# A change to a kernel

A Trainium2 kernel in raw Bass. Each change is traced through the code before it is run; then its result is given, and at the end why.

## The inputs

The reference program's inputs, by name, type and shape:

~~~text
x: float32 [16, 64, 512]
ctx_4096: float32 [16, 64, 512]
L0_attn_Wqkv: float32 [1536, 512]
L0_attn_q_ln_w: float32 [512]
L0_attn_q_ln_b: float32 [512]
L0_attn_k_ln_w: float32 [512]
L0_attn_k_ln_b: float32 [512]
L0_attn_Wout: float32 [512, 512]
L0_xattn_Wq: float32 [4096, 512]
L0_xattn_Wk: float32 [1024, 512]
L0_xattn_Wv: float32 [1024, 512]
L0_xattn_Wd: float32 [512, 4096]
L0_ffn_W_gate: float32 [512, 8]
L0_ffn_b_gate: float32 [8]
L0_ffn_W_e: float32 [8, 512, 512]
L0_ffn_b_e: float32 [8, 512]
~~~

## The kernel

This version passes the check below. Parts that the changes do not touch are left out, as marked.

~~~python
from contextlib import ExitStack
import concourse.bass as bass
from concourse import mybir
F32 = mybir.dt.float32
F32R = mybir.dt.float32r
I32 = mybir.dt.int32
ALU = mybir.AluOpType
ACT = mybir.ActivationFunctionType
AX = mybir.AxisListType
P = 128
B, S, D = 16, 64, 512
TOK = B * S
NT = TOK // P
C = D // P
NH, HD = 32, 16
HPC = P // HD
G, HG, DK = 8, 4, 128
HALF = TOK // 2
TH = NT // 2
E = 8
CLIP = 8.0
EPS = 1e-5
SLOTS = 8
RING = 5
RSQRT_MAGIC = 1597463007.0
RSQRT_OPS = 2 + 3 * 3
class Chain:
    def __init__(self, eng, sem, base):
        self.eng, self.sem, self.base, self.k = eng, sem, base, 0
    def link(self, ins):
        self.k += 1
        ins.then_inc(self.sem, 1)
        self.eng.wait_ge(self.sem, self.base + self.k)
def wait(eng, sem, value):
    if not isinstance(value, int) or value > 0:
        eng.wait_ge(sem, value)
def products(nc, out, lhs, rhs, start=True, stop=True):
    (lh, ll), (rh, rl) = lhs, rhs
    nc.tensor.matmul(out, ll, rh, start=start, stop=False)
    nc.tensor.matmul(out, lh, rl, start=False, stop=False)
    return nc.tensor.matmul(out, lh, rh, start=False, stop=stop)
def rsqrt(nc, chain, var, y, t):
    chain.link(nc.vector.tensor_scalar(var, var, EPS, None, ALU.add))
    chain.link(nc.vector.tensor_scalar(y.bitcast(I32), var.bitcast(I32), -0.5, RSQRT_MAGIC, ALU.mult, ALU.add))
    for _ in range(3):
        chain.link(nc.vector.tensor_tensor(t, y, y, ALU.mult))
        chain.link(nc.vector.scalar_tensor_tensor(t, t, -0.5, var, ALU.mult, ALU.mult))
        chain.link(nc.vector.scalar_tensor_tensor(y, t, 1.5, y, ALU.add, ALU.mult))
def self_attention(nc, top, nt, x_rows, x_cols, w_qkv, w_out, ln_cols, alibi_bias, head_rows, ctx_cols, w_q):
    with ExitStack() as ctx:
        def sb(name, shape, dt=F32):
            return ctx.enter_context(nc.sbuf_tensor(name, shape, dt))
        def split(name, shape):
            return sb(name + "_hi", shape, F32R), sb(name + "_lo", shape, F32R)
        def sem(name):
            return ctx.enter_context(nc.semaphore(name))
        x_tok, ident = top["x_tok"], top["ident"]
        raw, wqkv = top["raw"], top["big"]
        wout = split("wout", [P, C, D])
        xt_raw = sb("xt_raw", [P, C, P])
        xt = split("xt", [P, C, P])
        qk_tok = sb("qk_tok", [P, 2, D])
        qk_col = sb("qk_col", [P, 2, C, P])
        k_col = sb("k_col", [P, 2, C, P])
        v_tok = sb("v_tok", [P, 2, D])
        qz = split("qz", [P, C, 2, P])
        kblk = [a[:].rearrange("p c (b h t) -> p c b h t", b=2, h=HPC) for a in top["xt"]]
        v_pair = sb("v_pair", [P, NH // 2, 2, 2, 2, HD], F32R)
        probs = sb("probs", [P, NH, S])
        pt = split("pt", [P, 2, HPC // 2, P])
        att = sb("att", [P, D])
        ot = split("ot", [P, C, P])
        bias = sb("alibi", [P, NH, S])
        heads = sb("heads", [P, HPC])
        lnp = sb("lnp", [P, 4, C])
        st6 = sb("st6", [P, 2, 6])
        mv = sb("mv", [P, 2, 2])
        rstd = sb("rstd", [P, 2])
        tmp2 = sb("tmp2", [P, 2])
        mx = sb("mx", [P, NH])
        den = sb("den", [P, NH])
        def ps(name):
            return ctx.enter_context(nc.psum_tensor(name, [P, D], F32))
        R = [ps("aR0"), ps("aR1")]
        SC = [ps("aS0"), ps("aS1")]
        T = [ps("aT0"), ps("aT1")]
        O, Y = ps("aO"), ps("aY")
        OY = [O, Y]
        raw_in = [sem(f"raw_in{i}") for i in range(SLOTS)]
        w_hi = sem("w_hi")
        w_lo = [sem("w_lo_dve"), sem("w_lo_pool")]
        x_in, par_in = sem("x_in"), sem("par_in")
        xt_in, xt_hi, xt_lo = sem("xt_in"), sem("xt_hi"), sem("xt_lo")
        zeroed, ident_z, ident_in = sem("zeroed"), sem("ident_z"), sem("ident_in")
        qkv_done = sem("qkv_done")
        clipped = sem("clipped")
        v_swapped = sem("v_swapped")
        qk_normed = sem("qk_normed")
        qt_done, kt_done = sem("qt_done"), sem("kt_done")
        q_affine, k_affine = sem("q_affine"), sem("k_affine")
        qz_hi, qz_lo = sem("qz_hi"), sem("qz_lo")
        k_hi, k_split = sem("a_k_hi"), sem("k_split")
        kblk_hi, kblk_lo = sem("kblk_hi"), sem("kblk_lo")
        v_hi, v_lo = sem("a_v_hi"), sem("a_v_lo")
        scores_done = sem("scores_done")
        masked = sem("masked")
        row_max = sem("row_max")
        shifted = sem("shifted")
        exp_done = sem("exp_done")
        summed, inverse = sem("summed"), sem("inverse")
        pt_done = sem("pt_done")
        pt_hi, pt_lo = sem("pt_hi"), sem("pt_lo")
        pv_done = sem("pv_done")
        att_out = sem("att_out")
        att_scaled, att_done = sem("att_scaled"), sem("att_done")
        ot_hi, ot_lo = sem("ot_hi"), sem("ot_lo")
        y_done, y_added = sem("y_done"), sem("y_added")
        later_hi, later_lo = sem("later_hi"), sem("later_lo")
        step_n = sem("a_step_n")
        def v_heads(b, h):
            return v_tok[h * S:(h + 1) * S, int(h != b), :].rearrange("p (r g d) -> p r g d", g=2, d=HD)[:, :, h, :]
        def v_place(part, b, h):
            return v_pair[h * S:(h + 1) * S, :, part, b, h, :]
        block = ctx.enter_context(nc.Block())
        NU = 3 * C + C
        LATER = 2 * C + HG
        BANKS = R + SC
        EARLY = range(NT - 2)
        LATER_AT = {NT - 2: range(0, 4), NT - 1: range(4, 9), NT: range(9, LATER)}
        def weight(n):
            return (wqkv, n) if n < 3 * C else (wout, n - 3 * C)
        @block.sync
        def _(sp):
            sp.dma_start(xt_raw[:], x_cols[0]).then_inc(xt_in, 16)
            for n in range(NU):
                if n >= SLOTS:
# ... lines 137 to 143 stand in the diff
            sp.dma_start(x_tok[:].rearrange("p (t d) -> p t d", t=NT), x_rows).then_inc(x_in, 16)
            def swap_v(n):
                sp.wait_ge(clipped, 3 * n + 3)
                for h in range(2):
                    sp.dma_start(v_tok[h * S:(h + 1) * S, 1, :],
                                 v_tok[(1 - h) * S:(2 - h) * S, 0, :]).then_inc(v_swapped, 16)
            def load_x(n):
                sp.wait_ge(xt_hi, n)
                sp.wait_ge(xt_lo, n)
                sp.dma_start(xt_raw[:], x_cols[n]).then_inc(xt_in, 16)
            def load_later(m):
                src = ctx_cols[m // 2, m % 2] if m < 2 * C else w_q[0, m - 2 * C]
                sp.dma_start(raw[:, m % SLOTS, :], src).then_inc(raw_in[m % SLOTS], 16)
            load_x(1)
            swap_v(0)
            for m in range(SLOTS):
                sp.wait_ge(w_lo[m % 2], (NU - SLOTS + m) // 2 + 1)
                load_later(m)
            with sp.Fori(2, NT) as n:
                load_x(n)
                swap_v(n - 1)
            swap_v(NT - 1)
            for m in range(SLOTS, LATER):
                sp.wait_ge(later_lo, m - SLOTS + 1)
                load_later(m)
        @block.tensor
        def _(pe):
            def project(n, js):
                pe.wait_ge(xt_hi, n + 1)
                pe.wait_ge(xt_lo, n + 1)
                for j in js:
                    wait(pe, clipped, 3 * n + max(j - 1, 0))
                    if isinstance(n, int):
                        for m in range(2):
                            pe.wait_ge(w_lo[m], C * (j + 1) // 2)
# ... lines 179 to 195 left out
            def scores(i, cs):
                if 0 in cs:
                    pe.wait_ge(qz_hi, i + 1)
                    pe.wait_ge(qz_lo, i + 1)
                    pe.wait_ge(kblk_hi, i + 1)
                for c in cs:
                    pe.wait_ge(kblk_lo, 4 * i + c + 1)
                    wait(pe, masked, 4 * i + max(c - 1, 0))
                    for b in range(2):
                        last = products(nc, SC[c % 2][:, :], [a[:, c, b, :] for a in qz],
                                        [a[:, c, b, :, :] for a in kblk], start=(b == 0), stop=(b == 1))
                    last.then_inc(scores_done, 1)
# ... lines 208 to 223 left out
                    pe.wait_ge(v_hi, i + 1)
                    pe.wait_ge(v_lo, 2 * i + 2)
                if c == 1:
                    wait(pe, y_added, i)
                wait(pe, att_out, 4 * i + c - 1)
                for j in range(HPC // 2):
                    cols = OY[c % 2][:, j * P:(j + 1) * P]
                    v = v_pair[:, HPC // 2 * c + j, :, :, :, :]
                    nc.tensor.matmul(cols, pt[1][:, c % 2, j, :], v, start=True, stop=False)
                    last = nc.tensor.matmul(cols, pt[0][:, c % 2, j, :], v, start=False, stop=True)
                last.then_inc(pv_done, 1)
            def turn_att(i):
                pe.wait_ge(att_scaled, i + 1)
                pe.wait_ge(pt_lo, 4 * i + 4)
                for c in range(C):
                    last = nc.tensor.transpose(T[0][:, c * P:(c + 1) * P], att[:, c * P:(c + 1) * P], ident[:])
                last.then_inc(att_done, 1)
            def project_out(i):
                pe.wait_ge(ot_hi, i + 1)
                pe.wait_ge(ot_lo, i + 1)
                pe.wait_ge(att_out, 4 * i + 4)
                for c in range(C):
                    last = products(nc, Y[:, :], [a[:, c, :] for a in ot], [a[:, c, :] for a in wout],
# ... lines 247 to 255 stand in the diff
                if one:
                    turn_q(i + 1)
                if before:
                    project_out(i - 1)
                if two:
                    project(i + 2, (0,))
                turn_probs(i, 0, one)
                turn_probs(i, 1, one)
                if two:
                    project(i + 2, (1,))
                weigh(i, 0)
                turn_probs(i, 2, one)
                weigh(i, 1)
                turn_probs(i, 3, one)
                if two:
                    project(i + 2, (2,))
                weigh(i, 2)
                weigh(i, 3)
            pe.wait_ge(ident_in, 1)
            project(0, range(3))
            turn_k(0)
            turn_q(0)
            project(1, range(3))
            for m in range(2):
                pe.wait_ge(w_lo[m], NU // 2)
# ... lines 281 to 283 left out
            step(NT - 2, two=False)
            step(NT - 1, one=False, two=False)
# ... lines 286 to 291 left out
        def _(act):
# ... lines 293 to 342 left out
            def later(ms):
                for m in ms:
                    act.wait_ge(raw_in[m % SLOTS], 16 * ((NU + m) // SLOTS) + 16)
                    if m == 0:
                        act.wait_ge(qkv_done, 3 * NT)
                    nc.scalar.activation(wqkv[0][:, m, :], raw[:, m % SLOTS, :], ACT.Copy).then_inc(later_hi, 1)
            def step(i, before=True, one=True, two=True):
# ... lines 350 to 352 left out
                if two:
# ... lines 354 to 360 left out
                if not two:
# ... lines 362 to 368 left out
                        spread_k(i + 1, (2 * c, 2 * c + 1))
                if one:
                    spread_v(i + 1)
            split_x(0)
            for n in range(NU):
                act.wait_ge(raw_in[n % SLOTS], 16 * (n // SLOTS) + 16)
                w, at = weight(n)
                nc.scalar.activation(w[0][:, at, :], raw[:, n % SLOTS, :], ACT.Copy).then_inc(w_hi, 1)
            act.wait_ge(par_in, 48)
            act.wait_ge(zeroed, 3)
            split_x(1)
            affine(0, 1)
            split_k(0)
            affine(0, 0)
            spread_q(0)
            spread_k(0, range(HPC))
            spread_v(0)
            step(0, before=False)
            with act.Fori(1, NT - 2) as i:
                step(i)
            step(NT - 2, two=False)
            step(NT - 1, one=False, two=False)
            later(LATER_AT[NT])
            att_hi(NT - 1)
            nt.split_hi(act, EARLY, BANKS)
        @block.vector
        def _(dve):
            STEPS_N = 2 + RSQRT_OPS
            def clip(n, item, dst):
                dve.wait_ge(qkv_done, 3 * n + item + 1)
                nc.vector.tensor_scalar(dst, R[item % 2][:, :], CLIP, -CLIP, ALU.min, ALU.max).then_inc(clipped, 1)
            def clip_v(n):
                wait(dve, v_hi, n)
                wait(dve, v_lo, 2 * n)
                clip(n, 2, v_tok[:, 0, :])
            def clip_q(n):
                wait(dve, qt_done, n)
                clip(n, 0, qk_tok[:, 0, :])
            def stats(n):
                wait(dve, kt_done, n)
                clip(n, 1, qk_tok[:, 1, :])
                chain = Chain(dve, step_n, STEPS_N * n)
                dve.wait_ge(clipped, 3 * n + 2)
                for j in range(2):
                    last = nc.vector.bn_stats(st6[:, j, :], qk_tok[:, j, :])
                chain.link(last)
                nc.vector.memset(tmp2[:], 0.0)
                for j in range(2):
                    last = nc.vector.bn_aggr(mv[:, j, :], st6[:, j, :])
                chain.link(last)
                return chain
            def norm(n):
                for j in range(2):
                    last = nc.vector.tensor_scalar(qk_tok[:, j, :], qk_tok[:, j, :], mv[:, j, 0:1], rstd[:, j:j + 1],
                                                   ALU.subtract, ALU.mult)
                last.then_inc(qk_normed, 1)
            def k_lo(n):
                dve.wait_ge(k_hi, n + 1)
                wait(dve, kblk_lo, 4 * n)
                nc.vector.tensor_tensor(k_col[:, 1, :, :].bitcast(F32R), qk_col[:, 1, :, :], k_col[:, 0, :, :],
                                        ALU.subtract).then_inc(k_split, 1)
            def half(f):
                return slice(f * NH // 2, (f + 1) * NH // 2)
            def mask(i, cs):
                if 0 in cs:
                    wait(dve, pt_done, 4 * i)
                for c in cs:
                    dve.wait_ge(scores_done, 4 * i + c + 1)
                    hs = slice(HPC * c, HPC * (c + 1))
                    nc.vector.scalar_tensor_tensor(probs[:, hs, :], SC[c % 2][:, :].rearrange("p (h k) -> p h k", k=S),
                                                   HD ** -0.5, bias[:, hs, :], ALU.mult, ALU.add).then_inc(masked, 1)
                    if c % 2 == 1:
                        f = c // 2
                        dve.wait_ge(masked, 4 * i + c + 1)
                        nc.vector.tensor_reduce(mx[:, half(f)], probs[:, half(f), :], AX.X, ALU.max).then_inc(row_max, 1)
            def sums(i, f):
                if f == 0:
                    wait(dve, att_scaled, i)
                dve.wait_ge(exp_done, 2 * i + f + 1)
                nc.vector.tensor_reduce(den[:, half(f)], probs[:, half(f), :], AX.X, ALU.add).then_inc(summed, 1)
            def invert(i):
                dve.wait_ge(summed, 2 * i + 2)
                nc.vector.reciprocal(den[:], den[:]).then_inc(inverse, 1)
            def probs_lo(i, c):
                dve.wait_ge(pt_hi, 4 * i + c + 1)
                nc.vector.tensor_tensor(pt[1][:, c % 2, :, :].rearrange("p j t -> p (j t)"), T[1 - c % 2][:, :],
                                        pt[0][:, c % 2, :, :].rearrange("p j t -> p (j t)").bitcast(F32),
                                        ALU.subtract).then_inc(pt_lo, 1)
            def gather(i, c):
# ... lines 458 to 460 left out
                for b in range(2):
                    rows = slice(b * S, (b + 1) * S)
                    parts = OY[c % 2][rows, :].rearrange("p (j x b gd) -> p j b gd x", x=2, b=2, gd=2 * HD)[:, :, b, :, :]
                    last = nc.vector.tensor_reduce(att[rows, c * P:(c + 1) * P].rearrange("p (j gd) -> p j gd", gd=2 * HD),
                                                   parts, AX.X, ALU.add)
                last.then_inc(att_out, 1)
            def att_lo(i):
                dve.wait_ge(ot_hi, i + 1)
                nc.vector.tensor_tensor(ot[1][:].rearrange("p c t -> p (c t)"), T[0][:, :],
                                        ot[0][:].rearrange("p c t -> p (c t)").bitcast(F32),
                                        ALU.subtract).then_inc(ot_lo, 1)
            def add_out(i):
                dve.wait_ge(y_done, i + 1)
                rows = x_tok[:, bass.ds(i * D, D)]
                nc.vector.tensor_tensor(rows, Y[:, :], rows, ALU.add).then_inc(y_added, 1)
            def step(i, before=True, one=True, two=True):
                mask(i, (0, 1))
                if before:
                    att_lo(i - 1)
                mask(i, (2, 3))
                if one:
                    clip_v(i + 1)
                    k_lo(i + 1)
                else:
                    nt.stats(dve, EARLY)
                sums(i, 0)
                if before:
                    add_out(i - 1)
                if two:
                    clip_q(i + 2)
                probs_lo(i, 0)
                probs_lo(i, 1)
                sums(i, 1)
                invert(i)
                if two:
                    chain = stats(i + 2)
                gather(i, 0)
                probs_lo(i, 2)
                gather(i, 1)
                probs_lo(i, 3)
                if two:
                    rsqrt(nc, chain, mv[:, :, 1], rstd[:], tmp2[:])
                    norm(i + 2)
                elif not one:
# ... lines 505 to 515 stand in the diff
            clip_v(0)
            dve.wait_ge(zeroed, 3)
            k_lo(0)
            clip_q(1)
            rsqrt(nc, stats(1), mv[:, :, 1], rstd[:], tmp2[:])
            norm(1)
            dve.wait_ge(par_in, 48)
            dve.wait_ge(x_in, 16)
            step(0, before=False)
            with dve.Fori(1, NT - 2) as i:
                step(i)
            step(NT - 2, two=False)
            step(NT - 1, one=False, two=False)
            nt.norm(EARLY)
            att_lo(NT - 1)
            nt.split_lo(dve, EARLY, BANKS)
            add_out(NT - 1)
        @block.gpsimd
        def _(pool):
            def split_x(n):
                pool.wait_ge(xt_hi, n + 1)
                nc.gpsimd.tensor_tensor(xt[1][:], xt_raw[:], xt[0][:].bitcast(F32), ALU.subtract).then_inc(xt_lo, 1)
            def spread_k(n):
                pool.wait_ge(k_split, n + 1)
                wait(pool, scores_done, 4 * n)
                for c in range(C):
                    k = k_col[:, 1, c, :].rearrange("p (b t) -> p b t", b=2).unsqueeze(2)
                    nc.gpsimd.tensor_tensor(kblk[1][:, c, :, :, :], k.broadcast_to([P, 2, HPC, S]),
                                            heads[:].unsqueeze(1).unsqueeze(3).broadcast_to([P, 2, HPC, S]),
                                            ALU.mult).then_inc(kblk_lo, 1)
            def spread_q(n):
                pool.wait_ge(qz_hi, n + 1)
                for b in range(2):
                    cols = slice(b * S, (b + 1) * S)
                    last = nc.gpsimd.tensor_tensor(qz[1][:, :, b, cols], qk_col[:, 0, :, cols],
                                                   qz[0][:, :, b, cols].bitcast(F32), ALU.subtract)
                last.then_inc(qz_lo, 1)
            def spread_v(n):
                pool.wait_ge(v_hi, n + 1)
                if isinstance(n, int) and n == 0:
                    pool.wait_ge(kblk_lo, 4)
                else:
                    pool.wait_ge(att_scaled, n)
                for h in range(2):
                    for b in range(2):
                        last = nc.gpsimd.tensor_tensor(v_place(1, b, h), v_heads(b, h),
                                                       v_place(0, b, h).bitcast(F32), ALU.subtract)
                    last.then_inc(v_lo, 1)
                    pool.wait_ge(v_lo, 2 * n + h + 1)
            def shift(i, f):
                hf = slice(f * NH // 2, (f + 1) * NH // 2)
                v = probs[:, hf, :]
                pool.wait_ge(row_max, 2 * i + f + 1)
                nc.gpsimd.tensor_tensor(v, v, mx[:, hf].unsqueeze(2).broadcast_to([P, NH // 2, S]),
                                        ALU.subtract).then_inc(shifted, 1)
            def scale(i):
                pool.wait_ge(inverse, i + 1)
                pool.wait_ge(att_out, 4 * i + 4)
                v = att[:].rearrange("p (h d) -> p h d", d=HD)
                nc.gpsimd.tensor_tensor(v, v, den[:].unsqueeze(2).broadcast_to([P, NH, HD]),
                                        ALU.mult).then_inc(att_scaled, 1)
            def later(ms):
                for m in ms:
                    pool.wait_ge(later_hi, m + 1)
                    nc.gpsimd.tensor_tensor(wqkv[1][:, m, :], raw[:, m % SLOTS, :], wqkv[0][:, m, :].bitcast(F32),
                                            ALU.subtract).then_inc(later_lo, 1)
            def step(i, one=True, two=True):
                spread_v(i)
                shift(i, 0)
                if two:
                    split_x(i + 2)
                shift(i, 1)
                if one:
                    spread_k(i + 1)
                    spread_q(i + 1)
                if not two:
                    later(LATER_AT[i])
                scale(i)
            nc.gpsimd.memset(ident[:], 0.0).then_inc(ident_z, 1)
            pool.wait_ge(ident_z, 1)
            nc.gpsimd.affine_select(out=ident[:], in_=ident[:], compare_op=ALU.not_equal, fill=1.0, base=0,
                                    pattern=[[-1, P]], channel_multiplier=1).then_inc(ident_in, 1)
            split_x(0)
            for n in range(1, NU, 2):
                pool.wait_ge(w_hi, n + 1)
                w, at = weight(n)
                nc.gpsimd.tensor_tensor(w[1][:, at, :], raw[:, n % SLOTS, :], w[0][:, at, :].bitcast(F32),
                                        ALU.subtract).then_inc(w_lo[1], 1)
                if n < 7:
                    a = (qz[0], qz[1], v_pair)[n // 2]
                    nc.gpsimd.memset(a[:].bitcast(F32), 0.0).then_inc(zeroed, 1)
            split_x(1)
            pool.wait_ge(zeroed, 3)
            pool.wait_ge(par_in, 48)
            spread_q(0)
            spread_k(0)
            step(0)
            with pool.Fori(1, NT - 2) as i:
                step(i)
            step(NT - 2, two=False)
            step(NT - 1, one=False, two=False)
            later(LATER_AT[NT])
class NormTurn:
    def __init__(self, nc, ctx, name, top):
        self.nc, self.x_tok, self.ident, self.xt = nc, top["x_tok"], top["ident"], top["xt"]
        def sb(part, shape):
            return ctx.enter_context(nc.sbuf_tensor(name + part, shape, F32))
        self.st6, self.mv = sb("_st6", [P, NT, 6]), sb("_mv", [P, NT, 2])
        self.rstd, self.tmp = sb("_rstd", [P, NT]), sb("_tmp", [P, NT])
        self.step, self.normed, self.turned, self.hi, self.lo = [
            ctx.enter_context(nc.semaphore(name + part)) for part in ("_step", "_normed", "_turned", "_hi", "_lo")]
# ... lines 627 to 629 left out
    def stats(self, dve, ts):
        nc, chain = self.nc, Chain(dve, self.step, self.steps)
        for t in ts:
            last = nc.vector.bn_stats(self.st6[:, t, :], self.row(t))
        chain.link(last)
        for t in ts:
            last = nc.vector.bn_aggr(self.mv[:, t, :], self.st6[:, t, :])
        chain.link(last)
        self.steps += chain.k
    def invert(self, dve, ts):
        chain, cols = Chain(dve, self.step, self.steps), slice(ts[0], ts[-1] + 1)
        rsqrt(self.nc, chain, self.mv[:, cols, 1], self.rstd[:, cols], self.tmp[:, cols])
        self.steps += chain.k
    def norm(self, ts):
        for t in ts:
            self.nc.vector.tensor_scalar(self.row(t), self.row(t), self.mv[:, t, 0:1], self.rstd[:, t:t + 1],
                                         ALU.subtract, ALU.mult).then_inc(self.normed, 1)
# ... lines 647 to 660 left out
    def split_lo(self, dve, ts, banks):
        for t in ts:
            dve.wait_ge(self.hi, t + 1)
            self.nc.vector.tensor_tensor(self.xt[1][:, :, t * P:(t + 1) * P],
                                         banks[t % len(banks)][:, :].rearrange("p (c t) -> p c t", c=C),
                                         self.xt[0][:, :, t * P:(t + 1) * P].bitcast(F32),
                                         ALU.subtract).then_inc(self.lo, 1)
def cross_attention(nc, top, nt, nt2, w_q, w_kv, w_d, causal_bias, w_e):
    with ExitStack() as ctx:
        def sb(name, shape, dt=F32):
            return ctx.enter_context(nc.sbuf_tensor(name, shape, dt))
        def split(name, shape):
            return sb(name + "_hi", shape, F32R), sb(name + "_lo", shape, F32R)
        def sem(name):
            return ctx.enter_context(nc.semaphore(name))
        x_tok, ident = top["x_tok"], top["ident"]
        raw, xt = top["raw"], top["xt"]
# ... lines 678 to 692 left out
        def ps(name):
            return ctx.enter_context(nc.psum_tensor(name, [P, D], F32))
# ... lines 695 to 701 left out
        w_hi, w_lo = sem("c_w_hi"), sem("c_w_lo")
# ... lines 703 to 723 left out
        def _(sp):
            for n in range(FIRST):
                sp.dma_start(raw[:, n, :], w_kv[0, n]).then_inc(raw_in[n], 16)
            sp.dma_start(mask[:], causal_bias).then_inc(mask_in, 16)
            def stream(g):
                for j in range(PER):
                    if j >= HG and isinstance(g, int) and g == G - 1:
                        return
                    wait(sp, w_lo, unit(g, j) - RING + 1)
                    src = w_d[g, j] if j < HG else w_q[g + 1, j - HG] if j < 2 * HG else w_kv[g + 1, j - 2 * HG]
                    sp.dma_start(raw[:, slot(j)[0], :], src).then_inc(raw_in[slot(j)[0]], 16)
# ... lines 735 to 738 left out
            sp.wait_ge(w_lo, unit(G - 1, HG))
            for e in range(2):
                sp.dma_start(raw[:, e * C:(e + 1) * C, :],
                             w_e[e].rearrange("c p h -> p c h")).then_inc(top["we_in"][e], 16)
        @block.tensor
        def _(pe):
            def project_q(p, g, hf):
                for h in range(HG):
                    wait(pe, w_lo, PER * (g - 1) + FIRST + HG + h + 1)
# ... lines 748 to 759 left out
            def project_k(p, g, hf):
                pe.wait_ge(w_lo, PER * g + 1)
# ... lines 762 to 767 left out
            def project_v(p, g, hf):
                pe.wait_ge(w_lo, PER * g + 2)
# ... lines 770 to 780 left out
            def scores(s, ts):
                pe.wait_ge(q_lo, 4 * s + 4)
                pe.wait_ge(k_lo, s + 1)
                for t in ts:
                    wait(pe, st_out, 4 * s + t - 1)
                    last = products(nc, SC[t % 2][:, :], [a[:, t * P:(t + 1) * P] for a in k],
                                    [a[:, 2 * t:2 * t + 2, :, :] for a in q])
                    last.then_inc(keyed, 1)
# ... lines 789 to 817 left out
            def project_out(s, g, more):
                pe.wait_ge(w_lo, PER * g + FIRST + HG)
# ... lines 820 to 831 left out
            def step(s, g, hf, more=True):
# ... lines 833 to 842 left out
                if more:
                    scores(s + 1, (0, 1))
                    turn_v(s + 1)
                    scores(s + 1, (2, 3))
# ... lines 847 to 854 left out
            scores(0, (0, 1))
            turn_v(0)
            scores(0, (2, 3))
# ... lines 858 to 866 left out
        def _(act):
            def weights_hi(g, js):
                for j in js:
                    if g is None:
                        act.wait_ge(raw_in[j % RING], 16 * (j // RING) + 16)
                        src = raw[:, j % RING, :]
                        dst = wkv[0][:, j, :, :].rearrange("p c d -> p (c d)")
                    else:
                        n, use = slot(j)
                        act.wait_ge(raw_in[n], 16 * (2 * g + use) + 16)
                        src = raw[:, n, :]
# ... lines 878 to 886 left out
                    nc.scalar.activation(dst, src, ACT.Copy).then_inc(w_hi, 1)
# ... lines 888 to 927 left out
            def experts_hi(e):
# ... lines 929 to 931 left out
                for n in range(e * C, (e + 1) * C):
                    nc.scalar.activation(we[0][:, n, :], raw[:, n, :], ACT.Copy).then_inc(top["we_hi"], 1)
# ... lines 934 to 973 left out
        def _(dve):
            def lo(dst, src, hi, done):
                return nc.vector.tensor_tensor(dst, src, hi.bitcast(F32), ALU.subtract).then_inc(done, 1)
# ... lines 977 to 997 left out
            def mask_scores(s):
                wait(dve, pt_done, 2 * s)
                for u in range(2):
                    dve.wait_ge(scores_done, 2 * s + u + 1)
                    rows = probs[:, 2 * u:2 * u + 2, :, :, :].rearrange("p t r b k -> p (t r b) k")
                    nc.vector.scalar_tensor_tensor(rows, T[u][:, :].rearrange("p (n k) -> p n k", k=S), DK ** -0.5,
                                                   mask[:].unsqueeze(1).broadcast_to([P, 2 * HG, S]),
                                                   ALU.mult, ALU.add).then_inc(masked, 1)
# ... lines 1006 to 1009 left out
            def invert(s):
                dve.wait_ge(exp_done, s + 1)
                nc.vector.tensor_reduce(den[:], probs[:].rearrange("p t r b k -> p (t r b) k"), AX.X,
                                        ALU.add).then_inc(summed, 1)
                dve.wait_ge(summed, s + 1)
                nc.vector.reciprocal(den[:], den[:]).then_inc(inverse, 1)
            def add_out(s, hf, ts):
                for t in ts:
                    dve.wait_ge(y_done, 4 * s + t + 1)
                    row = nt.row(hf * TH + t)
                    nc.vector.tensor_tensor(row, R[t % 2][:, :], row, ALU.add).then_inc(y_added, 1)
            def step(s, hf, first=False, more=True):
# ... lines 1022 to 1029 left out
                invert(s)
# ... lines 1031 to 1034 left out
                else:
                    dve.wait_ge(y_added, 4 * s)
                    nt2.stats(dve, EARLY)
# ... lines 1038 to 1040 left out
                else:
                    nt2.invert(dve, EARLY)
# ... lines 1043 to 1050 left out
            nt.stats(dve, LATE)
            nt.invert(dve, LATE)
# ... lines 1053 to 1065 left out
            for t in range(TH - 1):
                add_out(2 * G - 1, 1, [t])
                dve.wait_ge(y_added, 4 * (2 * G - 1) + t + 1)
                nt2.stats(dve, [TH + t])
            add_out(2 * G - 1, 1, [TH - 1])
        @block.gpsimd
        def _(pool):
            def weights_lo(g, js):
                for j in js:
                    pool.wait_ge(w_hi, unit(g, j) + 1)
                    if g is None:
                        n, w, at = j % RING, wkv, j
                    else:
                        n = slot(j)[0]
                        w, at = (wd, j) if j < HG else (wq, j - HG) if j < 2 * HG else (wkv, j - 2 * HG)
                    if w is wd:
                        dst, hi = w[1][:, at, :], w[0][:, at, :]
                    else:
                        dst, hi = [w[m][:, at, :, :].rearrange("p c d -> p (c d)") for m in (1, 0)]
                    nc.gpsimd.tensor_tensor(dst, raw[:, n, :], hi.bitcast(F32), ALU.subtract).then_inc(w_lo, 1)
            def softmax(s):
                v2 = probs[:].rearrange("p t r b k -> p (t r b) k")
                pool.wait_ge(row_max, s + 1)
                nc.gpsimd.tensor_tensor(v2, v2, mx[:].unsqueeze(2).broadcast_to([P, 4 * TH, S]),
                                        ALU.subtract).then_inc(shifted, 1)
                pool.wait_ge(inverse, s + 1)
                nc.gpsimd.tensor_tensor(v2, v2, den[:].unsqueeze(2).broadcast_to([P, 4 * TH, S]),
                                        ALU.mult).then_inc(probs_done, 1)
            def step(s, g, hf):
                softmax(s)
                last = isinstance(g, int) and g == G - 1
                if hf == 0:
                    weights_lo(g, range(HG if last else 2 * HG))
                elif not last:
                    weights_lo(g, range(2 * HG, PER))
            weights_lo(None, range(FIRST))
# ... lines 1102 to 1108 left out
            for n in range(2 * C):
                pool.wait_ge(top["we_hi"], n + 1)
                nc.gpsimd.tensor_tensor(we[1][:, n, :], raw[:, n, :], we[0][:, n, :].bitcast(F32),
                                        ALU.subtract).then_inc(top["we_lo"], 1)
def experts(nc, top, nt, nt_out, w_gate, b_gate, w_e, b_e, before, out):
    with ExitStack() as ctx:
        def sb(name, shape, dt=F32):
            return ctx.enter_context(nc.sbuf_tensor(name, shape, dt))
        def split(name, shape):
            return sb(name + "_hi", shape, F32R), sb(name + "_lo", shape, F32R)
        def sem(name):
            return ctx.enter_context(nc.semaphore(name))
        x_tok = top["x_tok"]
        xt = top["xt"]
        raw = top["raw"][:].rearrange("p (e c) d -> p e c d", e=2)
# ... lines 1124 to 1138 left out
        def ps(name):
            return ctx.enter_context(nc.psum_tensor(name, [P, D], F32))
# ... lines 1141 to 1154 left out
        def _(sp):
            def load(e, par):
                wait(sp, we_lo, C * (e - 1))
                sp.dma_start(raw[:, par, :, :], w_e[e].rearrange("c p h -> p c h")).then_inc(we_in[par], 16)
# ... lines 1159 to 1206 left out
        def _(act):
            def weights_hi(n, par):
                act.wait_ge(we_in[par], 16 * n + 16)
                wait(act, item_done, NT * (2 * n + par - 1))
                for c in range(C):
                    nc.scalar.activation(we[0][:, par, c, :], raw[:, par, c, :], ACT.Copy).then_inc(we_hi, 1)
# ... lines 1213 to 1239 left out
        def _(dve):
            chain = Chain(dve, step_d, 0)
            def bias(e, t):
                dve.wait_ge(item_done, NT * e + t + 1)
                wait(dve, relu_done, NT * e + t - 3)
                nc.vector.tensor_tensor(pre[:, t % 4, :], F[t % 4][:, :], be[:, bass.ds(e * D, D)],
                                        ALU.add).then_inc(biased, 1)
            def add(e, t):
                dve.wait_ge(relu_done, NT * e + t + 1)
                row = nt.row(t)
                nc.vector.tensor_tensor(row, act_out[:, t % 4, :], row, ALU.add).then_inc(added, 1)
# ... lines 1251 to 1253 left out
            def choose():
                dve.wait_ge(gate_done, 1)
                chain.link(nc.vector.tensor_tensor(logits[:], GT[:, 0:NT * E].rearrange("p (t e) -> p t e", e=E),
                                                   bg[:].unsqueeze(1).broadcast_to([P, NT, E]), ALU.add))
# ... lines 1258 to 1260 left out
                chain.link(nc.vector.tensor_tensor(ties[:], other, mine, ALU.is_equal))
                chain.link(nc.vector.tensor_tensor(ties[:], ties[:], pred[:].unsqueeze(1).broadcast_to([P, NT, E, E]),
                                                   ALU.mult))
                chain.link(nc.vector.tensor_tensor(beats[:], beats[:], ties[:], ALU.add))
                chain.link(nc.vector.tensor_reduce(rank[:], beats[:], AX.X, ALU.add))
                nc.vector.tensor_scalar(share[:].rearrange("p (e t) -> p t e", t=NT), rank[:], 1.5, 0.5,
                                        ALU.is_lt, ALU.mult).then_inc(chosen, 1)
                dve.wait_ge(chosen, 1)
            def expert(e, par, last=False):
                pick(e, par)
                for t in range(NT):
                    bias(e, t)
                    if t >= 2:
                        add(e, t - 2)
                    else:
                        add(e - 1, t + NT - 2)
                    if last and t >= 2:
                        dve.wait_ge(added, NT * e + t - 1)
                        nt_out.stats(dve, [t - 2])
                    if last and t == TH + 1:
                        nt_out.invert(dve, range(TH))
                    if last and t == TH + 2:
                        nt_out.norm(range(TH))
            nt.stats(dve, [NT - 1])
            nt.invert(dve, LATE)
# ... lines 1286 to 1288 left out
            nc.vector.tensor_tensor(wg[1][:], wg_raw[:], wg[0][:].bitcast(F32), ALU.subtract).then_inc(wg_lo, 1)
# ... lines 1290 to 1297 left out
            for t in range(4, NT):
                bias(0, t)
                for done in ((0,), (1, 2), (3, 4), (5,))[t - 4]:
                    add(0, done)
# ... lines 1302 to 1308 left out
            add(E - 1, NT - 2)
            dve.wait_ge(added, NT * E - 1)
            nt_out.stats(dve, [NT - 2])
            add(E - 1, NT - 1)
            dve.wait_ge(added, NT * E)
            nt_out.stats(dve, [NT - 1])
            nt_out.invert(dve, range(TH, NT))
            nt_out.norm(range(TH, NT))
        @block.gpsimd
        def _(pool):
            def weights_lo(e, par):
                for c in range(C):
                    pool.wait_ge(we_hi, C * e + c + 1)
                    nc.gpsimd.tensor_tensor(we[1][:, par, c, :], raw[:, par, c, :], we[0][:, par, c, :].bitcast(F32),
                                            ALU.subtract).then_inc(we_lo, 1)
            with pool.Fori(1, E // 2) as n:
                weights_lo(2 * n, 0)
                weights_lo(2 * n + 1, 1)
def program(nc, io, out):
    with ExitStack() as ctx:
        def split(name, shape):
            return [ctx.enter_context(nc.sbuf_tensor(f"{name}_{part}", shape, F32R)) for part in ("hi", "lo")]
        top = {
            "x_tok": ctx.enter_context(nc.sbuf_tensor("x_tok", [P, NT * D], F32)),
            "ident": ctx.enter_context(nc.sbuf_tensor("ident", [P, P], F32)),
            "raw": ctx.enter_context(nc.sbuf_tensor("raw", [P, SLOTS, D], F32)),
            "xt": split("x_cols", [P, C, TOK]),
            "big": split("big", [P, 3 * C, D]),
            "we_in": [ctx.enter_context(nc.semaphore(f"we_in{e}")) for e in range(2)],
            "we_hi": ctx.enter_context(nc.semaphore("we_hi")),
            "we_lo": ctx.enter_context(nc.semaphore("we_lo")),
# ... lines 1340 to 1387 left out
~~~

## The check

Each version is built for the chip and then run in the instruction-level simulator with its race detector on. The run must end, and the outputs must be finite and agree with the reference within bounds. A version can fail by a data race, a semaphore race, a deadlock, NaN or inf, wrong values, a read of memory that it has not written, or a refusal by the build. The simulator fills memory that was never written with NaN and refuses most reads of bytes that still belong to an earlier tile.

## Change 1, to the kernel above

~~~diff
--- before.py
+++ after.py
@@ -137,7 +137,7 @@
                     sp.wait_ge(w_lo[n % 2], (n - SLOTS) // 2 + 1)
                 src = w_qkv[n] if n < 3 * C else w_out[n - 3 * C]
                 sp.dma_start(raw[:, n % SLOTS, :], src).then_inc(raw_in[n % SLOTS], 16)
-                if n == SLOTS - 1:
+                if n == 3 * C - 1:
                     sp.dma_start(lnp[:], ln_cols).then_inc(par_in, 16)
                     sp.dma_start(heads[:], head_rows).then_inc(par_in, 16)
                     sp.dma_start(bias[:], alibi_bias).then_inc(par_in, 16)
@@ -247,9 +247,9 @@
                                     start=(c == 0), stop=(c == C - 1))
                 last.then_inc(y_done, 1)
             def step(i, before=True, one=True, two=True):
+                scores(i, (0, 1))
                 if one:
                     turn_k(i + 1)
-                scores(i, (0, 1))
                 if before:
                     turn_att(i - 1)
                 scores(i, (2, 3))
@@ -505,11 +505,13 @@
                     nt.invert(dve, EARLY)
                 gather(i, 2)
                 gather(i, 3)
-            for n in range(0, NU, 2):
-                dve.wait_ge(w_hi, n + 1)
-                w, at = weight(n)
-                nc.vector.tensor_tensor(w[1][:, at, :], raw[:, n % SLOTS, :], w[0][:, at, :].bitcast(F32),
-                                        ALU.subtract).then_inc(w_lo[0], 1)
+            def weights_lo(ns):
+                for n in ns:
+                    dve.wait_ge(w_hi, n + 1)
+                    w, at = weight(n)
+                    nc.vector.tensor_tensor(w[1][:, at, :], raw[:, n % SLOTS, :], w[0][:, at, :].bitcast(F32),
+                                            ALU.subtract).then_inc(w_lo[0], 1)
+            weights_lo(range(0, 3 * C, 2))
             clip_q(0)
             rsqrt(nc, stats(0), mv[:, :, 1], rstd[:], tmp2[:])
             norm(0)
~~~

### Trace

1. The hunks, in order.
 - Hunk 1 (sync): the three parameter DMAs (`lnp`, `heads`, `bias`, semaphore `par_in`) move from after load n = 7 to after load n = 11 (`3 * C - 1`, C = 4).
 - Hunk 2 (tensor): in `step`, `scores(i, (0, 1))` moves ahead of `turn_k(i + 1)`. It touches banks SC[0], SC[1], the reads of `qz` and `kblk`, and whatever bank `turn_k` writes.
 - Hunk 3 (vector): the loop over `range(0, NU, 2)` becomes the function `weights_lo(ns)`, followed by one call, `weights_lo(range(0, 3 * C, 2))`. It touches `wqkv[1]`, `wout[1]`, `raw` and `w_lo[0]`.

2. Hunk 1, constants: NU = 3·4 + 4 = 16 and SLOTS = 8. The weight loop on sync runs n = 0..15, so n = 11 occurs exactly once. The three DMAs each add 16 to `par_in`, total 48. The readers wait `par_in` at 48: scalar before `affine(0, 1)`, gpsimd before `spread_q(0)`, vector before `step(0)`. A wait for the full 48 cannot be met by part of the DMAs.

3. Hunk 1, a cycle? To reach n = 11, sync waits `w_lo[n % 2]` at `(n - SLOTS) // 2 + 1`: n = 8 and 9 need 1, n = 10 and 11 need 2. The gpsimd increments of `w_lo[1]` come before its `par_in` wait. The scalar loop over all 16 units also precedes its `par_in` wait. On vector the splits come before `clip_q(0)`, and none needs `par_in`. No loop forms, so hunk 1 only delays the data.

4. Hunk 3, which units does vector now split? `range(0, 12, 2)` gives n = 0, 2, 4, 6, 8, 10, which is six increments of `w_lo[0]`. Before the change, `range(0, 16, 2)` gave eight, with n = 12 and 14 added. By `weight(n)` those are `(wout, 0)` and `(wout, 2)`.

5. Does anything else supply n = 12 and 14? After the call, the printed vector program goes `clip_q(0)`, `rsqrt(nc, stats(0), ...)`, `norm(0)`, `clip_v(0)`, `dve.wait_ge(zeroed, 3)`, `k_lo(0)`, `clip_q(1)`, `rsqrt(nc, stats(1), ...)`, `norm(1)`, the waits on `par_in` and `x_in`, then `step(0, before=False)`. No second `weights_lo` call stands there, and the diff adds only one call. The function name is new in this block, so no unchanged line of the vector block can call it. The gpsimd loop `for n in range(1, NU, 2)` handles odd n only and increments `w_lo[1]`. Thus `w_lo[0]` ends at 6 and `w_lo[1]` at 8.

6. Who waits on `w_lo[0]`, and for how much?
 - Sync weight loop: n = 8, 10, 12, 14 need 1, 2, 3, 4. All are met by 6.
 - Tensor `project(0, range(3))`: `C * (j + 1) // 2` gives 2, 4, 6. All are met, the last one exactly.
 - Tensor after `project(1, range(3))`: `for m in range(2): pe.wait_ge(w_lo[m], NU // 2)` needs 8 from each. `w_lo[1]` reaches 8, `w_lo[0]` stays at 6. This wait never passes.
 - Sync `load_later`: the wait is `(NU - SLOTS + m) // 2 + 1`. m = 0 needs `w_lo[0]` at 5, m = 2 needs 6, m = 4 needs 7. This wait never passes either, so sync stops before the loop that issues `load_x(2)`.

7. Could the tensor queue stop sooner, hiding this? `project(0, ...)` at j = 2 waits `clipped` at 1. `clip_q(0)` supplies it once `qkv_done` is 1, and vector reaches it after its sixth split. Vector's sixth split needs `w_hi` at 11. Scalar raises that from `raw_in`, fed by sync loads 8 to 10, which need at most 2 on `w_lo`. These waits advance. Turning k and q for item 0 lies partly in lines left out; at most it stops earlier by waiting, it cannot raise `w_lo[0]`.

8. Could a race come before the stop? Slot reuse: load n = 8..15 overwrites `raw[:, n - 8, :]`, and its wait equals the count of the split of unit n - 8. For n = 14 the value is (14 - 8)//2 + 1 = 4, the fourth even unit, n = 6. The scalar read is covered, since the vector split of the same unit waits `w_hi`. For later loads, m = 0 overwrites slot 0, last read by unit 8, the fifth even split; the wait is 5. m = 2 waits for 6, unit 10. Odd m = 1 and 3 wait `w_lo[1]` at 5 and 6. The overwrites that do occur are ordered. m = 4 would overwrite unit 12 in slot 4, and it is the one held.

9. Vector now enters `clip_q(0)` without the two `wout` splits in front. The clip reads R[0] only after `qkv_done` is 1 and writes `qk_tok[:, 0, :]`. Its new neighbour ahead is the split of unit 10, which writes `wqkv[1]`, a different buffer, so no same-engine hazard arises.

10. Hunk 2: is the reordering met? `step(0, before=False)` on tensor comes after the wait for `w_lo[m]` at 8, and the lines between do not increment `w_lo[0]`. So `scores(0, (0, 1))` never issues in its new place. The bank written by `turn_k` is in lines left out; whether the order would hold is not decided here, and it cannot be met first.

11. What then stands still? Vector passes its initial work and stops in `mask(0, (0, 1))` on `scores_done` at 1, which tensor never raises. Gpsimd and scalar wait on products of those. Sync waits on `w_lo[0]` at 7. Vector alone could raise `w_lo[0]`, and it has no further instruction that does. Even with vector unblocked the count would remain 6. The Trainium skill's page "Debugging Trainium Hangs" names an unsatisfiable set of semaphore waits as a usual cause of hangs, and this is one.

12. Weighing: the lost splits of units 12 and 14 leave `w_lo[0]` at 6 against waits for 7 and 8, on every schedule. Missing data in `wout[1]` would matter only after that wait, so an unwritten read or wrong values cannot come first. Hunk 1 is closed by the waits at 48, and hunk 2 is never reached. The forecast is a hang, with tensor on `w_lo[0]` at `NU // 2`.

Verdict before the run: it deadlocks (chance of passing: 2 in 100).

### Result

The version deadlocked.

~~~text
DeadlockException: Deadlock detected!
simulate(): machine quiescent with 14 timeline(s) still parked — deadlock:
  The program has branches, so an instruction said to be still to come may never run.
  Core 0: PE is stuck at I-245 (EventSemaphore, just before kernel.py:39): w_lo_dve (Sem128) is 6 and must be >= 8. Everything found on this core that adds to it has run; DVE I-1302 (TensorTensor, kernel.py:512) is the last in program order.
  Core 0: SP is stuck at I-96 (DMACopy, kernel.py:156): w_lo_dve (Sem128) is 6 and must be >= 7. Everything found on this core that adds to it 
~~~

## Trying a fix

Step 6 found it. PE's need of 8 is `NU // 2`, against 6 in `w_lo_dve`; SP's need of 7 is `load_later(4)`'s wait. The SP line is cut. The deferred `wout` splits, units 12 and 14, were never called; a repair must supply both before `step(0, before=False)`.

~~~diff
--- before.py
+++ after.py
@@ -516,4 +516,5 @@
             rsqrt(nc, stats(0), mv[:, :, 1], rstd[:], tmp2[:])
             norm(0)
+            weights_lo(range(3 * C, NU, 2))
             clip_v(0)
             dve.wait_ge(zeroed, 3)
~~~

The call adds units 12 and 14, so `w_lo[0]` reaches 8. Their inputs need at most 4 on that semaphore for the loads, and scalar converts all 16 units before its parameter wait, so no cycle forms. Slots 4 and 6 stay held until 7 and 8. The remaining risk is hunk 2, now reached for the first time: `scores` carries its own waits, but `turn_k` stands in left-out lines and may have relied on the old order. Chance of passing: 86 in 100.

The patched version passed the check.

The run confirms that the splits of units 12 and 14 were what was missing: the version now ends and passes. The patch cures the fault and keeps all three hunks, though the two splits now stand ahead of `clip_v(0)`, on which `swap_v(0)` waits; the printed waits would also allow the call after `clip_v(0)`. No run tested the new order of `scores` alone, and the patched version was not run on a chip.

## Why change 1 failed

The deciding rule is in the code: a `wait_ge` for more than all the increments ever issued add up to never passes. Before the change, the single loop over `range(0, NU, 2)` issued one increment for each even unit, eight in all, so both absolute waits were met. The skill page on hangs lists unsatisfiable semaphore waits as a cause, so a chip would hang as well; not run.

The trace in hindsight. The forecast was right, for the real cause. Steps 4 to 6 decided it, and they hold.

Step 10 says that the lines between do not raise `w_lo[0]`, and step 7 passes over parts of turning k and q; both touch left-out lines. The message settles both, since PE got as far as its wait for `NU // 2` and DVE's last adding instruction had run. Step 10 leaves the `scores` reordering and the bank of `turn_k` open. The failing version never reached the new order; the patched version keeps it and passed, in the simulator only and together with the other hunks.

To carry over. When a loop that raises a semaphore is made into a function called with a shorter range, count the increments over all calls and compare the total with every absolute wait on that semaphore in any queue, here among them `NU // 2` and the slot reuse in `load_later`.
